# A change to a kernel

A Trainium2 kernel in raw Bass. Each change is traced through the code before it is run; then its result is given, and at the end why.

## The inputs

The reference program's inputs, by name, type and shape:

~~~text
x: float32 [6250, 128]
src: int32 [106250]
dst: int32 [106250]
edge_attr_128: float32 [106250, 128]
edge_weight: float32 [106250]
L0_gnn_W1: float32 [3, 128, 128]
L0_gnn_b1: float32 [3, 128]
L0_gnn_g1: float32 [3, 128]
L0_gnn_be1: float32 [3, 128]
L0_gnn_W2: float32 [3, 128, 128]
L0_gnn_b2: float32 [3, 128]
L0_gnn_gbn: float32 [2, 128]
L0_gnn_bbn: float32 [2, 128]
L1_gnn_W1: float32 [128, 128]
L1_gnn_b1: float32 [128]
L1_gnn_W2: float32 [128, 128]
L1_gnn_b2: float32 [128]
L2_gnn_W_l: float32 [128, 128]
L2_gnn_b_l: float32 [128]
L2_gnn_W_r: float32 [128, 128]
L2_gnn_gamma: float32 [128]
L2_gnn_beta: float32 [128]
L3_gnn_W_pool: float32 [128, 128]
L3_gnn_b_pool: float32 [128]
L3_gnn_W1_self: float32 [128, 128]
L3_gnn_W1_neigh: float32 [128, 128]
L3_gnn_b1: float32 [128]
L3_gnn_W2_self: float32 [128, 128]
L3_gnn_W2_neigh: float32 [128, 128]
L3_gnn_b2: float32 [128]
~~~

## The kernel

This version passes the check below. Parts that the changes do not touch are left out, as marked.

~~~python
import numpy as np
from contextlib import ExitStack
import concourse.bass as bass
from concourse import mybir
N = 6250
E = 106250
D = 128
GT = 8
G = 2 * -(-E // (2 * 128 * GT))
T = G * GT
EP = T * 128
GE = GT * 128
W = 128
NR = N + 150
BLK = 625
NBLK = N // BLK
TN = 125
TPB = BLK // TN
BIG = 3.0e38
CHUNK = -(-N // (G // 2))
MAX_PASS = 0
CPIECE = 1 << 22
CROW = 32000
CJ = 640
SUBJ = 5
NSUB = 10
NPAN = 4
HALF = 375
TW = SUBJ * BLK
NTURN = 4
KEYW = 8192.0
KRW = GE + 256
NEAR = 255
KRS = GE - 128 + NEAR
NWP = 3
ZPARTS = 5
ZEROS_AT = {"built": 5, "dense1": (1, 2) * 5, "taken1": 5, "dense2": (1, 0) * 5, "taken2": 10,
            "dense3": (1, 0) * 5, "taken3": 5}
WEIGH_AT = {2: (0,) + (5,) * 8 + (0,), 3: (4,) * 9 + (0,), 4: (6,) * 4 + (4,) + (0,) * 5}
BN_EPS = 1e-5
NORM_EPS = 1e-12
def build_program(nc, a, out):
    F32, I32, BF16 = mybir.dt.float32, mybir.dt.int32, mybir.dt.bfloat16
    ALU, ACT, AX = mybir.AluOpType, mybir.ActivationFunctionType, mybir.AxisListType
    ctx = ExitStack()
    with ctx:
        def sb(name, shape, dt=F32):
            return ctx.enter_context(nc.sbuf_tensor(name, shape, dt))
        def sem(name):
            return ctx.enter_context(nc.semaphore(name))
        table = nc.dram_tensor("table", [NR, D], F32).ap()
        start_penalty = nc.dram_tensor("start_penalty", [G, GE], F32).ap()
        key_rows = nc.dram_tensor("key_rows", [G, KRW], F32).ap()
        counts = nc.dram_tensor("counts", [NBLK + 1, CPIECE], BF16).ap()
        turned = nc.dram_tensor("turned", [NBLK, 128, NBLK * TW], BF16).ap()
        shares = nc.dram_tensor("shares", [NBLK + 1, CPIECE], F32).ap()
        shares_flat = shares.rearrange("c (e o) -> (c e) o", o=1)
        blank = nc.dram_tensor("blank", [128, 6400], F32).ap()
        share_rows = nc.dram_tensor("share_rows", [1, EP + 256], F32).ap()
        counts_flat = counts.rearrange("c (e o) -> (c e) o", o=1)
        X = sb("X", [128, N])
        HH = sb("HH", [128, 6400])
        AA = sb("AA", [128, 6400])
        BB = sb("BB", [128, 6400])
        H, A, B = HH[:, 0:N + W], AA[:, 0:N + W], BB[:, 0:N]
        DEG = sb("DEG", [128, N + W])
        WS = H
        PAN = sb("PAN", [128, 6400])
# ... lines 69 to 80 left out
        SSB = sb("SSB", [128, 2 * BLK])
        SS = [SSB[:, b * BLK:(b + 1) * BLK] for b in range(2)]
        ST = [sb(f"ST{b}", [128, TPB, D]) for b in range(2)]
# ... lines 84 to 152 left out
        near_w, near_k, same, before, behind = (BB[0:G, j * KRW:(j + 1) * KRW] for j in range(5))
# ... lines 154 to 157 left out
        KR = [BB[:, b * KRW:b * KRW + KRS] for b in range(2)]
        share_at = spare[:, :].bitcast(I32)
        share = dst_f
        KW = [[BB[:, (2 * b + j) * KRW:(2 * b + j) * KRW + KRS] for j in range(2)] for b in range(2)]
        share_key = BB[:, 4 * KRW:4 * KRW + T]
# ... lines 163 to 167 left out
        turn_tmp = [BB[:, j * T:(j + 1) * T] for j in range(3)]
        lo_gap = BB[:, 2560:2560 + T]
        lo_spare = BB[:, 2560 + T:2560 + 2 * T]
        hi_gap = BB[:, 2560 + 2 * T:2560 + 3 * T]
        key_e = BB[:, 2560 + 3 * T:2560 + 4 * T]
        equal_to = BB[:, 2560 + 4 * T:2560 + 4 * T + 384].bitcast(BF16)
        left = [AA[:, b * 640:(b + 1) * 640].rearrange("p (j f) -> p j f", f=D) for b in range(2)]
        PS = ctx.enter_context(nc.psum_tensor("PS", [128, 4096], F32))
        blk_ps = [PS[:, 1024 * b:1024 * b + BLK] for b in range(2)]
        row_ps = [PS[:, 2048 + 1024 * b:2048 + 1024 * b + TPB * 128] for b in range(2)]
        back_ps = [PS[:, 1024 * b:1024 * b + TPB * 128].rearrange("p (j n) -> p j n", j=TPB)[:, :, 0:TN]
                   for b in range(2)]
        dense_ps = [[PS[:, 1024 * b + 512 * h:1024 * b + 512 * h + n] for h, n in ((0, HALF), (1, BLK - HALF))]
                    for b in range(2)]
        degree_ps = [[PS[:, 2048 + 1024 * b + 512 * h:2048 + 1024 * b + 512 * h + n]
                      for h, n in ((0, HALF), (1, BLK - HALF))] for b in range(2)]
        turn_ps = [PS[:, 2048 + 512 * m:2048 + 512 * m + 320].bitcast(BF16).rearrange("p (k n) -> p k n", n=128)
                   for m in range(4)]
        unit_ps = [PS[:, 2048 + 512 * h:2048 + 512 * h + 4 * G].rearrange("p (k g) -> p k g", k=4) for h in range(2)]
        agg_ps = [PS[:, 512 * b:512 * b + W] for b in range(2)]
        extra_ps = [PS[:, 1024 + 512 * b:1024 + 512 * b + W] for b in range(2)]
        msg_ps = [PS[:, 1024:2048], PS[:, 3072:4096]]
        rev_ps = PS[:, 2048:3072]
        loaded_first = sem("loaded_first")
        loaded = sem("loaded")
        dve_chain = sem("dve_chain")
        const_ready = sem("const_ready")
        lohi_ps = sem("lohi_ps")
        lohi_done = sem("lohi_done")
        base_ps = sem("base_ps")
        setup_done = sem("setup_done")
        flag_ps = sem("flag_ps")
        flag_ready = sem("flag_ready")
        general_slots = sem("general_slots")
        general_full = sem("general_full")
        general_used = sem("general_used")
        pen_out = sem("pen_out")
        source_zero = sem("source_zero")
        zero_out = [sem(f"zero_out{b}") for b in range(2)]
        zeroed = sem("zeroed")
        plan_ready = sem("plan_ready")
        key_done = sem("key_done")
        key_out = sem("key_out")
        kr_in = [sem(f"kr_in{b}") for b in range(2)]
        kr_used = sem("kr_used")
        slot_chain = sem("slot_chain")
        place_chain = sem("place_chain")
        slot_ready = sem("slot_ready")
        counted = [sem(f"counted{b}") for b in range(2)]
        built = sem("built")
        split_chain = sem("split_chain")
        xp_ready = sem("xp_ready")
        panel_in = [sem(f"panel_in{u}") for u in range(NPAN)]
        panel_used = sem("panel_used")
        panel_summed = sem("panel_summed")
        places_free = sem("places_free")
        stage_ready = sem("stage_ready")
        turn_full = sem("turn_full")
        turn_taken = sem("turn_taken")
        turned_out = [sem(f"turned_out{u}") for u in range(NTURN)]
        in_diag = sem("in_diag")
        in_full = sem("in_full")
        in_kept = sem("in_kept")
        scale_diag = sem("scale_diag")
        scale_full = sem("scale_full")
        scale_kept = sem("scale_kept")
        near_in = sem("near_in")
        blank_out = sem("blank_out")
        blanked = [sem(f"blanked{c}") for c in range(NBLK)]
        shares_blank = sem("shares_blank")
        share_rows_out = sem("share_rows_out")
        kw_in = [sem(f"kw_in{b}") for b in range(2)]
        kw_used = sem("kw_used")
        share_ready = sem("share_ready")
        shares_out = sem("shares_out")
        wpanel_in = [sem(f"wpanel_in{u}") for u in range(NWP)]
        wpanel_used = sem("wpanel_used")
        unit_chain = sem("unit_chain")
        unit_rows = sem("unit_rows")
        unit_full = sem("unit_full")
        unit_kept = sem("unit_kept")
        dense_full = sem("dense_full")
        dense_taken = sem("dense_taken")
        rows_split = sem("rows_split")
        gathered = [sem(f"gathered{b}") for b in range(2)]
        sel_ready = sem("sel_ready")
        summed = sem("summed")
        floored = sem("floored")
        placed = sem("placed")
        pass_clear = sem("pass_clear")
        msg_full = sem("msg_full")
        pen_in = [sem(f"pen_in{b}") for b in range(2)]
        diag_ready = sem("diag_ready")
        scanned = sem("scanned")
        rev_full = sem("rev_full")
        rev_kept = sem("rev_kept")
        lin_src = sem("lin_src")
        lin_full = sem("lin_full")
        lin_taken = sem("lin_taken")
        aff_done = sem("aff_done")
        stats_done = sem("stats_done")
        bn_var = sem("bn_var")
        bn_sd = sem("bn_sd")
        bn_coef = sem("bn_coef")
        ss_ready = sem("ss_ready")
        ss_kept = sem("ss_kept")
        rows_full = sem("rows_full")
        rows_staged = sem("rows_staged")
        rows_out = [sem(f"rows_out{b}") for b in range(2)]
        row_measured = sem("row_measured")
        row_var = sem("row_var")
        row_rooted = sem("row_rooted")
        row_inverse = sem("row_inverse")
        row_chain = sem("row_chain")
        back_full = sem("back_full")
        sq_ready = sem("sq_ready")
        norm_full = sem("norm_full")
        length_chain = sem("length_chain")
        sd_ready = sem("sd_ready")
        scaled = sem("scaled")
        yT_kept = sem("yT_kept")
        tick = sb("tick", [128, 4])
        block = ctx.enter_context(nc.Block())
        def cols(i, b):
            return bass.ds(i * (2 * BLK) + b * BLK, BLK)
        def tiles(i, b, ahead=0):
            return bass.ds(i * (2 * GT) + (b + ahead) * GT, GT)
        def bc(col, n):
            return col.to_broadcast([128, n])
        def rows_written(eng, n):
            for b in range(2):
                eng.wait_ge(rows_out[b], 16 * (NBLK // 2) * n)
        def pool_gather(pool, q, source):
            for g in range(G):
                if q == MAX_PASS:
                    pool.wait_ge(msg_full, g + 1)
                else:
                    pool.wait_ge(summed, q * G + g + 1)
                for k in range(GT):
                    t = g * GT + k
                    nc.gpsimd.indirect_dma_start(
                        out=gbuf[g % 2][:, k, :], out_offset=None, in_=source,
                        in_offset=bass.IndirectOffsetOnAxis(ap=src_i[:, t:t + 1], axis=0),
                    ).then_inc(gathered[g % 2], 16)
        def q_sel(q):
            return q * (G + 1) - (1 if q > MAX_PASS else 0)
        def gathered_value(q, i):
            return i * (16 * GT) + 16 * GT * (1 + q * (G // 2))
        def piece(of, c):
            return of[bass.ds(c, 1), 0:128 * CROW].rearrange("a (p f) -> (a p) f", p=128)
        def load_panel(eng, n, of, i, b, s, also=None):
            u = b * NSUB + s
            need = i * (2 * NSUB) + (NBLK * NSUB * n + u + 1)
            if also is not None:
                need = eng.snap(need, min_val=1, max_val=NBLK * NSUB * (n + 1))
                eng.wait_ge(also, need)
            eng.wait_ge(panel_used, need)
            eng.dma_start(panel[u % NPAN].rearrange("p j d -> p (j d)"),
                          piece(of, i * 2 + b)[:, s * SUBJ * CJ:(s + 1) * SUBJ * CJ]).then_inc(panel_in[u % NPAN], 16)
        def sp_turned_panels(sp, n):
            with sp.Fori(0, NBLK // 2) as i:
                for b in range(2):
                    for s in range(NSUB):
                        u = b * NSUB + s
                        sp.wait_ge(panel_used, i * (2 * NSUB) + (NBLK * NSUB * n + u + 1))
                        sp.dma_start(turned_panel[u % NPAN],
                                     turned[bass.ds(i * 2 + b, 1), :, s * TW:(s + 1) * TW].rearrange("a p f -> (a p) f")
                                     ).then_inc(panel_in[u % NPAN], 16)
        def sp_panels(sp, n, of, also=None):
            with sp.Fori(0, NBLK // 2) as i:
                for b in range(2):
                    for s in range(NSUB):
                        load_panel(sp, n, of, i, b, s, also)
# ... lines 341 to 395 left out
        def keep_dense(act, n, i, b):
            act.wait_ge(dense_full, NBLK * n + i * 2 + (b + 1))
            for h, (lo, w) in enumerate(((0, HALF), (HALF, BLK - HALF))):
                at = bass.ds(i * (2 * BLK) + (b * BLK + lo), w)
                last = nc.scalar.activation(A[:, at], dense_ps[b][h], ACT.Copy)
            last.then_inc(dense_taken, 1)
        slices, known_blank = [0], [0]
        def blank_slices(act, n):
            while known_blank[0] < slices[0] // ZPARTS:
                act.wait_ge(blanked[known_blank[0]], 16 * ZPARTS)
                act.sem_inc(shares_blank, 1)
                known_blank[0] += 1
            for _ in range(n):
                c, q = divmod(slices[0], ZPARTS)
                act.dma_start(piece(shares, c)[:, q * 6400:(q + 1) * 6400], blank).then_inc(blanked[c], 16)
                slices[0] += 1
        loads_begun = [0]
        def share_loads(act, n):
            for g in range(loads_begun[0], loads_begun[0] + n):
                b = g % 2
                if g > 1:
                    act.wait_ge(kw_used, g - 1)
                for row, to in ((key_rows[g:g + 1, 1:1 + KRS], KW[b][0]),
                                (share_rows[0:1, g * GE + 1:g * GE + 1 + KRS], KW[b][1])):
                    act.dma_start(to, bass.AP(row.tensor, row.offset, [[1, 128], [1, KRS]])).then_inc(kw_in[b], 16)
            loads_begun[0] += n
        def shares_read(stages):
            return sum(sum(WEIGH_AT[m]) for m in stages)
        def keep_degrees(act, c):
            act.wait_ge(in_full, c + 1)
            for h, (lo, w) in enumerate(((0, HALF), (HALF, BLK - HALF))):
                last = nc.scalar.activation(DEG[:, c * BLK + lo:c * BLK + lo + w], degree_ps[c % 2][h], ACT.Copy)
            last.then_inc(in_kept, 1)
# ... lines 429 to 447 left out
        def zero_piece(act, c):
            zeros = SSB[:, 0:1000].bitcast(BF16).unsqueeze(1).to_broadcast([128, CROW // 2000, 2000])
            act.dma_start(counts[c:c + 1, 0:128 * CROW].rearrange("a (p r f) -> (a p) r f", p=128, f=2000),
                          zeros).then_inc(zero_out[c % 2], 16)
        def act_zero(act):
            for c in range(NBLK):
                act.wait_ge(zero_out[c % 2], 16 * (c // 2 + 1))
                act.sem_inc(zeroed, 1)
                if c + 1 < NBLK:
                    zero_piece(act, c + 1)
# ... lines 458 to 462 left out
            def loads(i, b, subs):
                for s in subs:
                    load_panel(act, 0, counts, i, b, s)
            def groups_done(i, b):
                need = act.value_load(gneed_i[0:1, bass.ds(i * 2 + b, 1)], min_val=1, max_val=G)
                act.wait_ge(built, need)
            def turn_panel(i, b, s):
                u = b * NSUB + s
                if not isinstance(i, int) or u >= NTURN:
                    act.wait_ge(turned_out[u % NTURN], i * (16 * 2 * NSUB // NTURN) + 16 * (u // NTURN))
                for t in range(TPB):
                    m = (u * TPB + t) % 4
                    act.wait_ge(turn_full, i * (2 * NSUB * TPB) + (u * TPB + t + 1))
                    nc.scalar.activation(stage[u % NTURN][0:TN, t, :, :], turn_ps[m][0:TN, :, 0:TN], ACT.Copy,
                                         accum_out=in_sums[:, s, bass.ds(i * (2 * TPB) + (b * TPB + t), 1)]
                                         ).then_inc(turn_taken, 1)
                act.sem_inc(panel_used, 1)
                act.wait_ge(turn_taken, i * (2 * NSUB * TPB) + (u * TPB + TPB + 4))
                act.dma_start(turned[s:s + 1, :, bass.ds(i * (2 * TW) + b * TW, TW)].rearrange("a p f -> (a p) f"),
                              stage[u % NTURN].rearrange("p t k n -> p (t k n)")).then_inc(turned_out[u % NTURN], 16)
            def chunk(i, b):
                groups_done(i, b)
                loads(i, b, range(NPAN))
                for s in range(NSUB):
                    turn_panel(i, b, s)
                    if s + NPAN < NSUB:
                        loads(i, b, (s + NPAN,))
                keep_dense(act, 0, i, b)
            act.wait_ge(stage_ready, 1)
            for b in range(2):
                chunk(0, b)
            with act.Fori(1, NBLK // 2) as i:
                for b in range(2):
                    chunk(i, b)
            act.wait_ge(dense_taken, NBLK + 2)
            act.wait_ge(places_free, 1)
            act.sem_inc(lin_src, NBLK)
            act.wait_ge(blank_out, 16)
            blank_slices(act, ZEROS_AT["built"])
        def sp_build(sp, late_loads):
            def keys_in(i, b):
                sp.wait_ge(kr_used, i * 2 + (b + 1))
                row = key_rows[bass.ds(i * 2 + b, 1), 1:1 + KRS]
                sp.dma_start(KR[b], bass.AP(row.tensor, row.offset, [[1, 128], [1, KRS]])).then_inc(kr_in[b], 16)
            sp.wait_ge(key_out, 16)
            for b in range(2):
                keys_in(0, b)
            late_loads()
            sp.dma_start(blank.rearrange("p (m f) -> p m f", m=8),
                         SSB[:, 0:800].unsqueeze(1).to_broadcast([128, 8, 800])).then_inc(blank_out, 16)
            for at in (0, EP + 128):
                sp.dma_start(share_rows[0:1, at:at + 128], SSB[0:1, 0:128]).then_inc(share_rows_out, 16)
            with sp.Fori(1, G // 2) as i:
                for b in range(2):
                    keys_in(i, b)
        def pool_build(pool):
            pool.wait_ge(plan_ready, 1)
            group = pool.alloc_register("count_group")
            pool.reg_mov(group, 1)
            with pool.Fori(0, G // 2) as i:
                for b in range(2):
                    g = pool.snap(group, min_val=1, max_val=G)
                    need = pool.value_load(zneed_i[0:1, bass.ds(i * 2 + b, 1)], min_val=1, max_val=NBLK)
                    pool.wait_ge(zeroed, need)
                    pool.wait_ge(slot_ready, g)
                    pool.reg_add(group, group, 1)
                    for k in range(GT):
                        nc.gpsimd.indirect_dma_start(
                            out=counts_flat, out_offset=bass.IndirectOffsetOnAxis(ap=idx_slot[b][:, k:k + 1], axis=0),
                            in_=val_slot[b][:, k:k + 1], in_offset=None).then_inc(counted[b], 16)
        def pool_shares(pool):
            need = pool.value_load(zneed_i[0:1, 0:1], min_val=1, max_val=NBLK)
            for g in range(G):
                pool.wait_ge(share_ready, g + 1)
                pool.wait_ge(shares_blank, need)
                need = pool.value_load(zneed_i[0:1, min(g + 1, G - 1):min(g + 1, G - 1) + 1], min_val=1, max_val=NBLK)
                for t in range(g * GT, (g + 1) * GT):
                    nc.gpsimd.indirect_dma_start(
                        out=shares_flat, out_offset=bass.IndirectOffsetOnAxis(ap=share_at[:, t:t + 1], axis=0),
                        in_=share[:, t:t + 1], in_offset=None).then_inc(shares_out, 16)
        places = [0]
        def placed_after(dve, ins):
            places[0] += 1
            ins.then_inc(place_chain, 1)
            dve.wait_ge(place_chain, places[0])
        def divided(dve, tmp, of, by, shift):
            tmp_i = tmp[2].bitcast(I32)
            placed_after(dve, nc.vector.tensor_scalar(tmp_i, of, 1.0 / by, shift, ALU.mult, ALU.subtract))
            placed_after(dve, nc.vector.tensor_copy(tmp[0], tmp_i))
            placed_after(dve, nc.vector.scalar_tensor_tensor(out=tmp[1], in0=tmp[0], scalar=-float(by), in1=of,
                                                     op0=ALU.mult, op1=ALU.add))
            placed_after(dve, nc.vector.scalar_tensor_tensor(out=tmp[0], in0=tmp[1], scalar=float(by), in1=tmp[0],
                                                     op0=ALU.is_ge, op1=ALU.add))
            placed_after(dve, nc.vector.scalar_tensor_tensor(out=tmp[1], in0=tmp[0], scalar=-float(by), in1=of,
                                                     op0=ALU.mult, op1=ALU.add))
        def dve_places(dve):
            divided(dve, tmp, dst_f[:, :], BLK, 0.4992)
            placed_after(dve, nc.vector.tensor_scalar(hi_gap, tmp[0], float(NBLK), float(CPIECE), ALU.subtract, ALU.mult))
            placed_after(dve, nc.vector.tensor_tensor(out=lo_gap, in0=tmp[1], in1=lo_spare, op=ALU.subtract))
            divided(dve, tmp, src_f[:, 0:T], TN, 0.496)
            placed_after(dve, nc.vector.scalar_tensor_tensor(out=lo_gap, in0=tmp[0], scalar=float(CJ), in1=lo_gap,
                                                     op0=ALU.mult, op1=ALU.add))
            placed_after(dve, nc.vector.scalar_tensor_tensor(out=lo_gap, in0=tmp[1], scalar=float(CROW), in1=lo_gap,
                                                     op0=ALU.mult, op1=ALU.add))
            placed_after(dve, nc.vector.scalar_tensor_tensor(out=key_e, in0=keyloc[:, 0:T], scalar=KEYW, in1=src_f[:, 0:T],
                                                     op0=ALU.mult, op1=ALU.add))
        def dve_late_plan(dve):
            placed_after(dve, nc.vector.tensor_tensor(
                out=under, in0=base_f.unsqueeze(1).to_broadcast([1, NBLK, G]),
                in1=limits[:, :].unsqueeze(2).to_broadcast([1, NBLK, G]), op=ALU.is_lt))
            placed_after(dve, nc.vector.tensor_reduce(out=gneed_f[:, :], in_=under, axis=AX.X, op=ALU.add))
            placed_after(dve, nc.vector.tensor_scalar(gneed_i[:, :], gneed_f[:, :], 1.0, None, ALU.max))
            placed_after(dve, nc.vector.tensor_copy(ident_h[:, :], ident[:, :]))
            dve.sem_inc(plan_ready, 1)
        def dve_share_places(dve):
            placed_after(dve, nc.vector.scalar_tensor_tensor(out=turn_tmp[0], in0=firsts[:, :], scalar=1000.0, in1=lo_gap,
                                                             op0=ALU.is_lt, op1=ALU.mult))
            placed_after(dve, nc.vector.scalar_tensor_tensor(out=turn_tmp[1], in0=firsts[:, :], scalar=1000.0, in1=hi_gap,
                                                             op0=ALU.is_lt, op1=ALU.mult))
            placed_after(dve, nc.vector.tensor_tensor(out=turn_tmp[2].bitcast(I32), in0=turn_tmp[0], in1=lo_spare,
                                                      op=ALU.add))
            placed_after(dve, nc.vector.tensor_scalar(turn_tmp[0].bitcast(I32), turn_tmp[1], float(NBLK * CPIECE), None,
                                                      ALU.add))
            placed_after(dve, nc.vector.tensor_tensor(out=share_at, in0=turn_tmp[2].bitcast(I32),
                                                      in1=turn_tmp[0].bitcast(I32), op=ALU.bitwise_or))
        def share_keys(dve, backs):
            if backs:
                dve.wait_ge(back_full, NBLK * backs + 2)
            placed_after(dve, nc.vector.scalar_tensor_tensor(out=share_key, in0=keyloc[:, 0:T], scalar=KEYW,
                                                             in1=src_i[:, 0:T], op0=ALU.mult, op1=ALU.add))
        shares_begun = [0]
        def dve_shares(dve, n):
            for g in range(shares_begun[0], shares_begun[0] + n):
                b = g % 2
                dve.wait_ge(kw_in[b], 32 * (g // 2 + 1))
                for k in range(GT):
                    t = g * GT + k
                    last = nc.vector.scalar_tensor_tensor(
                        out=share_junk[k], in0=KW[b][0][:, k * 128:k * 128 + NEAR], scalar=share_key[:, t:t + 1],
                        in1=KW[b][1][:, k * 128:k * 128 + NEAR], op0=ALU.is_equal, op1=ALU.mult,
                        accum_out=share[:, t:t + 1])
                last.then_inc(kw_used, 1)
                dve.wait_ge(kw_used, g + 1)
                dve.sem_inc(share_ready, 1)
            shares_begun[0] += n
        def split_rows(dve, n, rows, rest, i, b, at, taken, value):
            step = 2 * NBLK * n + i * 4 + 2 * b
            nc.vector.tensor_copy(xpart[0][0:TN, at, :], rows).then_inc(split_chain, 1)
            dve.wait_ge(split_chain, step + 1)
            nc.vector.tensor_tensor(out=rest, in0=rows, in1=xpart[0][0:TN, at, :], op=ALU.subtract).then_inc(taken, 1)
            dve.wait_ge(taken, value)
            nc.vector.tensor_copy(xpart[1][0:TN, at, :], rest).then_inc(split_chain, 1)
            dve.wait_ge(split_chain, step + 2)
            nc.vector.tensor_tensor(out=xpart[2][0:TN, at, :], in0=rest, in1=xpart[1][0:TN, at, :],
                                    op=ALU.subtract).then_inc(xp_ready, 1)
        def dve_split(dve, r):
            with dve.Fori(0, NBLK // 2) as i:
                for b in range(2):
                    dve.wait_ge(rows_staged, NBLK * r + i * 2 + (b + 3))
                    split_rows(dve, r + 1, ST[b][0:TN, :, :], left[b][0:TN, :, :], i, b,
                               bass.ds(i * (2 * TPB) + b * TPB, TPB), ss_kept, NBLK * r + i * 2 + (b + 3))
# ... lines 624 to 675 left out
            def step(n, ins):
                ins.then_inc(unit_chain, 1)
                dve.wait_ge(unit_chain, n)
# ... lines 679 to 694 left out
        def dve_keep_units(dve):
            dve.wait_ge(unit_full, 1)
            for h in range(2):
                last = nc.vector.tensor_copy(ew[:, 0:T].rearrange("p (g k) -> p k g", k=GT)[:, 4 * h:4 * h + 4, :],
                                             unit_ps[h])
            last.then_inc(unit_kept, 1)
        def pe_units(pe):
            pe.wait_ge(unit_rows, 1)
            for k in range(GT):
                last = nc.tensor.transpose(unit_ps[k // 4][:, k % 4, :], unit_w[:, k * 128:(k + 1) * 128], ident[0:G, 0:G])
            last.then_inc(unit_full, 1)
# ... lines 706 to 734 left out
            def scale(i, b):
                nc.vector.tensor_tensor(
                    out=scale_mat[b], in0=ident[0:TN, 0:TN].unsqueeze(1).to_broadcast([TN, TPB, TN]),
                    in1=rdeg[0:TN, bass.ds(i * (2 * TPB) + b * TPB, TPB)].unsqueeze(2).to_broadcast([TN, TPB, TN]),
                    op=ALU.mult).then_inc(scale_diag, 1)
            def mean(i, b):
                dve.wait_ge(scale_kept, i * 2 + (b + 3))
                dve.wait_ge(panel_used, NPAN + NBLK * NSUB * 3 + i * (2 * NSUB) + (b + 1) * NSUB)
                for h, (lo, w) in enumerate(((0, HALF), (HALF, BLK - HALF))):
                    at = bass.ds(i * (2 * BLK) + (b * BLK + lo), w)
                    last = nc.vector.tensor_tensor(out=A[:, at], in0=A[:, at], in1=dense_ps[b][h], op=ALU.mult)
                last.then_inc(yT_kept, 1)
# ... lines 747 to 755 left out
        def dve_in_mean(dve):
            share_keys(dve, 2)
            for c in range(NBLK):
                dve_shares(dve, WEIGH_AT[4][c])
                dve.wait_ge(panel_used, NPAN + NBLK * NSUB * 4 + (c + 1) * NSUB)
                degree_mean(dve, c)
            dve.wait_ge(lin_src, 4 * NBLK)
        def degree_mean(dve, c):
            for h, (lo, w) in enumerate(((0, HALF), (HALF, BLK - HALF))):
                at = slice(c * BLK + lo, c * BLK + lo + w)
                last = nc.vector.tensor_tensor(out=A[:, at], in0=DEG[:, at], in1=dense_ps[c % 2][h], op=ALU.mult)
            last.then_inc(lin_src, 1)
        def dve_weighted(dve):
            for c in range(NBLK):
                dve.wait_ge(wpanel_used, (c + 1) * NSUB)
                degree_mean(dve, c)
            dve.wait_ge(lin_src, 6 * NBLK)
# ... lines 773 to 785 left out
        def act_scales(act):
            act.wait_ge(xp_ready, 4 * NBLK)
            for c in range(NBLK):
                act.wait_ge(scale_full, c + 1)
                for h, (lo, w) in enumerate(((0, HALF), (HALF, BLK - HALF))):
                    last = nc.scalar.activation(A[:, c * BLK + lo:c * BLK + lo + w], degree_ps[c % 2][h], ACT.Copy)
                last.then_inc(scale_kept, 1)
                blank_slices(act, ZEROS_AT["dense3"][c])
                share_loads(act, WEIGH_AT[3][c])
            blank_slices(act, ZEROS_AT["taken3"])
        def act_shares(act):
            for c in range(NBLK):
                if c == 1:
                    blank_slices(act, 0)
                share_loads(act, WEIGH_AT[4][c])
            act.wait_ge(kw_used, G)
        def pe_max(pe, q):
            def weigh(i, b):
                pe.wait_ge(gathered[b], gathered_value(q, i))
                pe.wait_ge(diag_ready, i * 2 + (b + 1))
                pe.wait_ge(scanned, i * 2 + (b + 1))
                for k in range(GT):
                    last = nc.tensor.matmul(msg_ps[b][:, k * 128:(k + 1) * 128], gbuf[b][:, k, :],
                                            diag[:, k, :], start=True, stop=True)
                last.then_inc(msg_full, 1)
# ... lines 811 to 835 left out
            def diagonals(i, b):
                act.wait_ge(msg_full, i * 2 + (b + 2))
                for k in range(GT):
                    last = nc.scalar.activation(diag[:, k, :], ident[:, :], ACT.Copy,
                                                scale=ew[:, bass.ds(i * (2 * GT) + (b * GT + k), 1)])
                last.then_inc(diag_ready, 1)
            def keep(i, b):
                act.wait_ge(rev_full, i * 2 + (b + 1))
                act.wait_ge(summed, MAX_PASS * G + i * 2 + (b + 2))
                nc.scalar.activation(scan_rows_flat, rev_ps, ACT.Copy).then_inc(rev_kept, 1)
# ... lines 846 to 854 left out
        def invert(dve, array, floor, n, i=None):
            part = array[:, 0:N] if i is None else array[:, bass.ds(i * CHUNK, CHUNK)]
            ins = nc.vector.tensor_scalar(part, part, floor, None, ALU.max)
            if i is None:
                dve.drain()
            else:
                ins.then_inc(floored, 1)
                dve.wait_ge(floored, n * (G // 2) + i + 1)
                nc.vector.tensor_copy(tick[:, 3:4], tick[:, 2:3])
            nc.vector.reciprocal(part, part)
            if i is None:
                dve.drain()
# ... lines 867 to 890 left out
        def sp_max(sp):
            with sp.Fori(0, G // 2) as i:
                for b in range(2):
                    sp.wait_ge(scanned, i * 2 + (b + 1))
                    sp.dma_start(pen[b], start_penalty[bass.ds(i * 2 + b, 1), :].to_broadcast([128, GE])
                                 ).then_inc(pen_in[b], 16)
        def block_matmul(ps, left, src, i, b, start, stop):
            nc.tensor.matmul(ps[:, 0:512], left, src[:, bass.ds(i * (2 * BLK) + b * BLK, 512)],
                             start=start, stop=stop)
            return nc.tensor.matmul(ps[:, 512:BLK], left,
                                    src[:, bass.ds(i * (2 * BLK) + (b * BLK + 512), BLK - 512)],
                                    start=start, stop=stop)
        def pe_linear(pe, n, terms, after_src=None, free=None):
            with pe.Fori(0, NBLK // 2) as i:
                for b in range(2):
                    if after_src is not None:
                        pe.wait_ge(after_src[0], after_src[1] + i * 2 + (b + 1))
                    if free is not None:
                        pe.wait_ge(free[0], free[1])
                    pe.wait_ge(lin_taken, NBLK * n + i * 2 + (b + 1))
                    for j, (w, src) in enumerate(terms):
                        last = block_matmul(blk_ps[b], wt[w], src, i, b, j == 0, j == len(terms) - 1)
                    last.then_inc(lin_full, 1)
            pe.wait_ge(lin_taken, NBLK * (n + 1) + 2)
        def act_linear(act, n, func, bias, dst):
            with act.Fori(0, NBLK // 2) as i:
                for b in range(2):
                    act.wait_ge(lin_full, NBLK * n + i * 2 + (b + 1))
                    nc.scalar.activation(dst[:, cols(i, b)], blk_ps[b], func, bias=vec[bias]).then_inc(lin_taken, 1)
# ... lines 920 to 933 left out
        def act_linear_rows(act, n, r, func, bias):
            def block_of(i, b):
                act.wait_ge(lin_full, NBLK * n + i * 2 + (b + 1))
                act.wait_ge(rows_full, NBLK * r + i * 2 + (b + 1))
                nc.scalar.activation(SS[b][:, :], blk_ps[b], func, bias=vec[bias]).then_inc(ss_ready, 1)
            in_pairs(act, block_of, lambda i, b: act_row(act, r, i, b))
            act.sem_inc(lin_taken, NBLK)
        def pe_linear_rows(pe, n, r, w, src):
            def block_of(i, b):
                pe.wait_ge(ss_ready, NBLK * r - 1 + i * 2 + b)
                block_matmul(blk_ps[b], wt[w], src, i, b, True, True).then_inc(lin_full, 1)
            def row_of(i, b):
                pe_row(pe, r, i, b)
            in_pairs(pe, block_of, row_of)
            pe.wait_ge(rows_staged, NBLK * (r + 1) + 2)
        def act_affine(act, m, src, dst=None, ss=None):
            act.wait_ge(bn_coef, m + 1)
            if ss is None:
                with act.Fori(0, NBLK // 2) as i:
                    for b in range(2):
                        nc.scalar.activation(dst[:, cols(i, b)], src[:, cols(i, b)], ACT.Relu, bias=cf[:, 4:5],
                                             scale=cf[:, 3:4]).then_inc(aff_done, 1)
                return
            def block_of(i, b):
                act.wait_ge(rows_full, NBLK * ss + i * 2 + (b + 1))
                act.wait_ge(ss_kept, NBLK * ss + i * 2 + (b + 1))
                nc.scalar.activation(SS[b][:, :], src[:, cols(i, b)], ACT.Relu, bias=cf[:, 4:5],
                                     scale=cf[:, 3:4]).then_inc(ss_ready, 1)
            in_pairs(act, block_of, lambda i, b: act_row(act, ss, i, b))
        def dve_stats(dve, n, s, src):
            with dve.Fori(0, NBLK // 2) as i:
                for b in range(2):
                    dve.wait_ge(lin_taken, NBLK * n + i * 2 + (b + 3))
                    for h, (lo, w) in enumerate(((0, 313), (313, 312))):
                        nc.vector.bn_stats(stats[:, bass.ds(i * 4 + (2 * b + h), 1), :].rearrange("p a s -> p (a s)"),
                                           src[:, bass.ds(i * (2 * BLK) + (b * BLK + lo), w)]
                                           ).then_inc(stats_done, 1)
        def dve_batchnorm(dve, m, gamma, beta):
            dve.wait_ge(stats_done, 2 * NBLK * (m + 1))
            nc.vector.bn_aggr(mv[:, :], stats[:, :, :].rearrange("p a s -> p (a s)")).then_inc(bn_var, 1)
            dve.wait_ge(bn_sd, m + 1)
            link(dve, nc.vector.reciprocal(cf[:, 1:2], cf[:, 0:1]))
            link(dve, nc.vector.tensor_tensor(out=cf[:, 3:4], in0=cf[:, 1:2], in1=vec[gamma], op=ALU.mult))
            link(dve, nc.vector.tensor_tensor(out=cf[:, 2:3], in0=cf[:, 3:4], in1=mv[:, 0:1], op=ALU.mult))
            nc.vector.tensor_tensor(out=cf[:, 4:5], in0=vec[beta], in1=cf[:, 2:3],
                                    op=ALU.subtract).then_inc(bn_coef, 1)
        def act_batchnorm(act, m):
            act.wait_ge(bn_var, m + 1)
            nc.scalar.activation(cf[:, 0:1], mv[:, 1:2], ACT.Sqrt, bias=eps_bn[:, :]).then_inc(bn_sd, 1)
        def pe_row(pe, r, i, b):
            pe.wait_ge(ss_ready, NBLK * r + i * 2 + (b + 1))
            pe.wait_ge(rows_staged, NBLK * r + i * 2 + (b + 1))
            for j in range(TPB):
                last = nc.tensor.transpose(row_ps[b][0:TN, j * 128:(j + 1) * 128],
                                           SS[b][:, j * TN:(j + 1) * TN], ident[:, :])
            last.then_inc(rows_full, 1)
        def pe_rows(pe, r):
            with pe.Fori(0, NBLK // 2) as i:
                for b in range(2):
                    pe_row(pe, r, i, b)
            pe.wait_ge(rows_staged, NBLK * (r + 1) + 2)
        def act_row(act, r, i, b):
            act.wait_ge(rows_full, NBLK * r + i * 2 + (b + 3))
            if r or not isinstance(i, int) or i:
                act.wait_ge(rows_out[b], 16 * (NBLK // 2) * r + i * 16)
            nc.scalar.activation(ST[b][0:TN, :, :], row_ps[b][0:TN, :].rearrange("p (j f) -> p j f", j=TPB),
                                 ACT.Copy).then_inc(rows_staged, 1)
        def sp_keep_rows(sp, r):
            with sp.Fori(0, NBLK // 2) as i:
                for b in range(2):
                    sp.wait_ge(rows_staged, NBLK * r + i * 2 + (b + 3))
                    sp.dma_start(h_rows[0:TN, bass.ds(i * (2 * TPB) + b * TPB, TPB), :], ST[b][0:TN, :, :]
                                 ).then_inc(rows_out[b], 16)
        def load_wpanel(sp, u):
            c, p = divmod(u, NSUB)
            sp.dma_start(wpanel[u % NWP].rearrange("p j d -> p (j d)"),
                         piece(shares, c)[:, p * SUBJ * CJ:(p + 1) * SUBJ * CJ]).then_inc(wpanel_in[u % NWP], 16)
        def sp_first_wpanels(sp):
            sp.wait_ge(shares_out, 16 * T)
            sp.wait_ge(summed, G + 2)
            for u in range(NWP):
                load_wpanel(sp, u)
        def sp_wpanels(sp):
            for u in range(NWP, NBLK * NSUB):
                sp.wait_ge(wpanel_used, u - NWP + 1)
                load_wpanel(sp, u)
        def sp_rows(sp, r, where):
            with sp.Fori(0, NBLK // 2) as i:
                for b in range(2):
                    sp.wait_ge(rows_staged, NBLK * r + i * 2 + (b + 3))
                    sp.dma_start(where[cols(i, b), :].rearrange("(j p) f -> p j f", p=TN),
                                 ST[b][0:TN, :, :]).then_inc(rows_out[b], 16)
        def dve_rownorm(dve, k, r, term, after, twice=False, by_length=False, pieces=None):
            def add(i, b):
                dve.wait_ge(after[0], after[1] + i * 2 + (b + 1))
                dve.wait_ge(rows_full, NBLK * r + i * 2 + (b + 1))
                if by_length:
                    ins = nc.vector.tensor_copy(SS[b][:, :], term[:, cols(i, b)])
                elif twice:
                    ins = nc.vector.scalar_tensor_tensor(out=SS[b][:, :], in0=X[:, cols(i, b)], scalar=2.0,
                                                         in1=term[:, cols(i, b)], op0=ALU.mult, op1=ALU.add)
                else:
                    ins = nc.vector.tensor_tensor(out=SS[b][:, :], in0=X[:, cols(i, b)],
                                                  in1=term[:, cols(i, b)], op=ALU.add)
                ins.then_inc(ss_ready, 1)
            def normalize(i, b):
                dve.wait_ge(rows_full, NBLK * r + i * 2 + (b + 3))
                for j in range(TPB):
                    last = nc.vector.bn_stats(row_stats[0:TN, b, j, :], row_ps[b][0:TN, j * 128:(j + 1) * 128])
                last.then_inc(row_measured, 1)
                dve.wait_ge(row_measured, NBLK * k + i * 2 + (b + 1))
                nc.vector.tensor_copy(tick[:, 3:4], tick[:, 2:3])
                for j in range(TPB):
                    last = nc.vector.bn_aggr(row_mv[0:TN, b, j, :], row_stats[0:TN, b, j, :])
                if by_length:
                    mean, var = row_mv[0:TN, b, :, 0], row_mv[0:TN, b, :, 1]
                    last.then_inc(row_chain, 1)
                    dve.wait_ge(row_chain, i * 6 + (3 * b + 1))
                    nc.vector.tensor_tensor(out=mean, in0=mean, in1=mean, op=ALU.mult).then_inc(row_chain, 1)
                    dve.wait_ge(row_chain, i * 6 + (3 * b + 2))
                    last = nc.vector.tensor_tensor(out=var, in0=var, in1=mean, op=ALU.add)
                last.then_inc(row_var, 1)
                dve.wait_ge(row_rooted, NBLK * k + i * 2 + (b + 1))
                nc.vector.tensor_copy(tick[:, 3:4], tick[:, 2:3])
                if by_length:
                    nc.vector.tensor_scalar(row_sd[0:TN, b, :], row_sd[0:TN, b, :], NORM_EPS, None,
                                            ALU.max).then_inc(row_chain, 1)
                    dve.wait_ge(row_chain, i * 6 + (3 * b + 3))
                    nc.vector.tensor_copy(tick[:, 3:4], tick[:, 2:3])
                nc.vector.reciprocal(row_sd[0:TN, b, :], row_sd[0:TN, b, :]).then_inc(row_inverse, 1)
                dve.wait_ge(row_inverse, NBLK * k + i * 2 + (b + 1))
                dve.wait_ge(rows_out[b], 16 * (NBLK // 2) * r + i * 16)
                if r < 7:
                    dve.wait_ge(back_full, NBLK * k + i * 2 + (b + 1))
                for j in range(TPB):
                    row = row_ps[b][0:TN, j * 128:(j + 1) * 128]
                    if by_length:
                        last = nc.vector.tensor_scalar(ST[b][0:TN, j, :], row, row_sd[0:TN, b, j:j + 1], 0.0,
                                                       ALU.mult, ALU.max)
                    else:
                        last = nc.vector.tensor_scalar(ST[b][0:TN, j, :], row, row_mv[0:TN, b, j, 0:1],
                                                       row_sd[0:TN, b, j:j + 1], ALU.subtract, ALU.mult)
                last.then_inc(rows_staged, 1)
                if pieces is not None:
                    done = (pieces - 2) * NBLK + i * 2 + (b + 1)
                    dve.wait_ge(rows_staged, NBLK * r + i * 2 + (b + 3))
                    split_rows(dve, pieces, ST[b][0:TN, :, :], left[b][0:TN, :, :], i, b,
                               bass.ds(i * (2 * TPB) + b * TPB, TPB), rows_split, done)
            in_pairs(dve, add, normalize)
        def act_rownorm(act, k, r, into=None, by_length=False):
            def root(i, b):
                act.wait_ge(row_var, NBLK * k + i * 2 + (b + 1))
                nc.scalar.activation(row_sd[0:TN, b, :], row_mv[0:TN, b, :, 1], ACT.Sqrt,
                                     bias=zero_c[0:TN, :] if by_length else eps_bn[0:TN, :],
                                     scale=float(D) if by_length else 1.0).then_inc(row_rooted, 1)
            def keep(i, b):
                act.wait_ge(back_full, NBLK * k + i * 2 + (b + 3))
                nc.scalar.activation(into[:, cols(i, b)].rearrange("p (j n) -> p j n", j=TPB), back_ps[b],
                                     ACT.Copy).then_inc(ss_kept, 1)
            in_pairs(act, root, keep if r < 7 else lambda i, b: None)
        def pe_rownorm(pe, k, r, kept=0):
            def back(i, b):
                pe.wait_ge(rows_staged, NBLK * r + i * 2 + (b + 3))
                pe.wait_ge(ss_kept, NBLK * kept + i * 2 + (b + 1))
                for j in range(TPB):
                    last = nc.tensor.transpose(back_ps[b][:, j, :], ST[b][0:TN, j, :], ident[0:TN, 0:TN])
                last.then_inc(back_full, 1)
            in_pairs(pe, lambda i, b: pe_row(pe, r, i, b), back if r < 7 else lambda i, b: None)
            if r < 7:
                pe.wait_ge(ss_kept, NBLK * (kept + 1) + 2)
        def act_squares(act):
            with act.Fori(0, NBLK // 2) as i:
                for b in range(2):
                    act.wait_ge(lin_taken, 5 * NBLK + i * 2 + (b + 3))
                    nc.scalar.activation(A[:, cols(i, b)], B[:, cols(i, b)], ACT.Square).then_inc(sq_ready, 1)
            with act.Fori(0, NBLK // 2) as i:
                for b in range(2):
                    act.wait_ge(norm_full, i * 2 + (b + 1))
                    act.wait_ge(scaled, i * 2 + (b + 1))
                    nc.scalar.activation(SS[b][:, :], blk_ps[b], ACT.Sqrt, bias=zero_c[:, :]).then_inc(sd_ready, 1)
        def pe_squares(pe):
            with pe.Fori(0, NBLK // 2) as i:
                for b in range(2):
                    pe.wait_ge(sq_ready, i * 2 + (b + 1))
                    pe.wait_ge(sd_ready, i * 2 + (b + 1))
                    block_matmul(blk_ps[b], ones[:, :], A, i, b, True, True).then_inc(norm_full, 1)
            pe.wait_ge(sd_ready, NBLK + 2)
# ... lines 1121 to 1133 left out
        def dve_times(dve, dst, other, op, tell, after=None):
            with dve.Fori(0, NBLK // 2) as i:
                for b in range(2):
                    if after is not None:
                        dve.wait_ge(after[0], after[1] + i * 2 + (b + 1))
                    nc.vector.tensor_tensor(out=dst[:, cols(i, b)], in0=dst[:, cols(i, b)],
                                            in1=other[:, cols(i, b)], op=op).then_inc(tell, 1)
        def dve_keep(dve, r):
            with dve.Fori(0, NBLK // 2) as i:
                for b in range(2):
                    dve.wait_ge(ss_ready, NBLK * r + i * 2 + (b + 1))
                    nc.vector.tensor_copy(A[:, cols(i, b)], SS[b][:, :]).then_inc(ss_kept, 1)
            dve.wait_ge(ss_kept, NBLK * (r + 1) + 2)
        chained = [0]
        def link(dve, ins):
            chained[0] += 1
            ins.then_inc(dve_chain, 1)
            dve.wait_ge(dve_chain, chained[0])
        def pool_general(pool, n, source):
            slots = pool.alloc_register(f"general_slots{n}")
            pool.reg_mov(slots, 3 * T * n + 3)
            with pool.Fori(0, T // 2) as i:
                for b in range(2):
                    pool.wait_ge(general_slots, pool.snap(slots, min_val=3, max_val=21 * T))
                    pool.reg_add(slots, slots, 3)
                    nc.gpsimd.indirect_dma_start(
                        out=gbuf[b][:, 0, :], out_offset=None, in_=source,
                        in_offset=bass.IndirectOffsetOnAxis(ap=idx_slot[b][:, 0:1], axis=0),
                    ).then_inc(gathered[b], 16)
        def pe_general(pe, n):
            with pe.Fori(0, T // 2) as i:
                for b in range(2):
                    pe.wait_ge(gathered[b], 16 * (T // 2) * n + i * 16 + 16)
                    nc.tensor.matmul(agg_ps[b], gbuf[b][:, 0, :], sel[b][:, 0, :], start=True, stop=True)
                    nc.tensor.matmul(extra_ps[b], bc(col_slot[b][:, 0:1], 128), ident[:, :],
                                     start=True, stop=True).then_inc(general_full, 1)
            pe.wait_ge(general_used, T * (n + 1))
# ... lines 1171 to 1203 left out
        def either(eng, usual, general):
            with eng.If(flag[eng] == 0):
                usual()
            with eng.Else():
                general()
        def load_flag(eng):
            eng.wait_ge(flag_ready, 1)
            flag[eng] = eng.snap(eng.value_load(flag_i[0:1, 0:1], min_val=0, max_val=1))
# ... lines 1212 to 1220 left out
            def late_loads():
                for dst, src in ((AA[:, :], a["x_rows"]), (src_i[:, :], a["src_t"]), (ew[:, :], a["ew_t"]),
                                 (weights[:, :, :], a["weights"]), (vectors[:, :], a["vectors"])):
                    sp.dma_start(dst, src).then_inc(loaded, 16)
                sp.dma_start(start_penalty, row_pen).then_inc(pen_out, 16)
                sp.dma_start(table[N:NR, :].rearrange("(p r) f -> p (r f)", p=75),
                             SSB[0:75, 0:2 * D]).then_inc(pen_out, 16)
            def usual(sp):
                sp_build(sp, late_loads)
                for b in range(2):
                    sp.sem_inc(rows_out[b], 16 * (NBLK // 2) * 5)
                for u in range(NTURN):
                    sp.wait_ge(turned_out[u], 16 * NBLK * NSUB // NTURN)
                sp.dma_start(X[:, :], a["x_t"]).then_inc(loaded, 16)
                sp_panels(sp, 1, counts, also=panel_summed)
                sp.wait_ge(panel_summed, 2 * NBLK * NSUB + NPAN)
                sp_panels(sp, 2, counts)
                sp_turned_panels(sp, 3)
                sp_panels(sp, 4, counts)
            def general(sp):
                late_loads()
                sp.dma_start(X[:, :], a["x_t"]).then_inc(loaded, 16)
                for r in range(5):
                    sp_rows(sp, r, table)
# ... lines 1245 to 1448 left out
            def general_mean():
                dve_general(dve, 4, a["dst_flat"], src_i, extra=WS, extra_cols=ew)
                dve_times(dve, A, DEG, ALU.mult, lin_src)
# ... lines 1452 to 1457 left out
            def general_max():
                dve_general(dve, 5, a["dst_flat"], src_i, scale=ew, maximum=True)
                invert(dve, WS, NORM_EPS, 1)
                dve_times(dve, A, WS, ALU.mult, lin_src)
            def usual_max():
                dve_max(dve, MAX_PASS, clears)
                dve.sem_inc(lin_src, NBLK)
            either(dve, usual_max, general_max)
            dve_rownorm(dve, 3, 6, B, after=(lin_taken, 10 * NBLK + 2), by_length=True)
            def general_weighted():
                dve_general(dve, 6, a["dst_flat"], src_i, scale=ew)
                nc.vector.tensor_tensor(out=A[:, 0:N], in0=A[:, 0:N], in1=WS[:, 0:N], op=ALU.mult)
                dve.drain()
                dve_times(dve, A, DEG, ALU.mult, lin_src)
# ... lines 1472 to 1521 left out
WEIGHTS = {
# ... lines 1523 to 1530 left out
VECTORS = {
# ... lines 1532 to 1537 left out
def kernel(**inputs):
    import concourse.bacc as bacc
    from concourse.bass_utils import run_bass_kernel_spmd
    def edges(x, tiles, pad):
        flat = np.full(tiles * 128, pad, x.dtype)
        flat[:x.size] = x
        return np.ascontiguousarray(flat.reshape(tiles, 128).T)
    def by_partition(x):
        rows = np.zeros((128, N // TN, D), x.dtype)
        rows[:TN] = x.reshape(N // TN, TN, D).transpose(1, 0, 2)
        return rows.reshape(128, -1)
    def with_edges(flat, before, after):
        long = np.concatenate([np.full(128, before, flat.dtype), flat, np.full(128, after, flat.dtype)])
        return np.ascontiguousarray(np.stack([long[g * GE:g * GE + KRW] for g in range(G)]))
# ... lines 1552 to 1575 left out
    handles = {n: nc.dram_tensor(f"in_{n}", v.shape, mybir.dt.from_np(v.dtype), kind="ExternalInput").ap()
               for n, v in arrays.items()}
    out = nc.dram_tensor("out", (N, D), mybir.dt.float32, kind="ExternalOutput").ap()
# ... lines 1579 to 1581 left out
~~~

## The check

Each version is built for the chip and then run in the instruction-level simulator with its race detector on. The run must end, and the outputs must be finite and agree with the reference within bounds. A version can fail by a data race, a semaphore race, a deadlock, NaN or inf, wrong values, a read of memory that it has not written, or a refusal by the build. The simulator fills memory that was never written with NaN and refuses most reads of bytes that still belong to an earlier tile.

## Change 1, to the kernel above

~~~diff
--- before.py
+++ after.py
@@ -239,7 +239,7 @@
         kw_in = [sem(f"kw_in{b}") for b in range(2)]
         kw_used = sem("kw_used")
         share_ready = sem("share_ready")
-        shares_out = sem("shares_out")
+        shares_out = [sem(f"shares_out{b}") for b in range(2)]
         wpanel_in = [sem(f"wpanel_in{u}") for u in range(NWP)]
         wpanel_used = sem("wpanel_used")
         unit_chain = sem("unit_chain")
@@ -537,9 +537,11 @@
                 pool.wait_ge(shares_blank, need)
                 need = pool.value_load(zneed_i[0:1, min(g + 1, G - 1):min(g + 1, G - 1) + 1], min_val=1, max_val=NBLK)
                 for t in range(g * GT, (g + 1) * GT):
+                    if t > 1:
+                        pool.wait_ge(shares_out[t % 2], 16 * (t // 2))
                     nc.gpsimd.indirect_dma_start(
                         out=shares_flat, out_offset=bass.IndirectOffsetOnAxis(ap=share_at[:, t:t + 1], axis=0),
-                        in_=share[:, t:t + 1], in_offset=None).then_inc(shares_out, 16)
+                        in_=share[:, t:t + 1], in_offset=None).then_inc(shares_out[t % 2], 16)
         places = [0]
         def placed_after(dve, ins):
             places[0] += 1
@@ -1009,7 +1011,8 @@
             sp.dma_start(wpanel[u % NWP].rearrange("p j d -> p (j d)"),
                          piece(shares, c)[:, p * SUBJ * CJ:(p + 1) * SUBJ * CJ]).then_inc(wpanel_in[u % NWP], 16)
         def sp_first_wpanels(sp):
-            sp.wait_ge(shares_out, 16 * T)
+            for b in range(2):
+                sp.wait_ge(shares_out[b], 16 * T // 2)
             sp.wait_ge(summed, G + 2)
             for u in range(NWP):
                 load_wpanel(sp, u)
~~~

### Trace

1. Hunks in order.
 - Semaphores: `shares_out` changes from one semaphore to a list of two, `shares_out0` and `shares_out1`.
 - `pool_shares`: for `t > 1` a new Pool wait `pool.wait_ge(shares_out[t % 2], 16 * (t // 2))` stands before each scatter, and the scatter increments `shares_out[t % 2]` by 16. It touches DRAM `shares` and SBUF `share`, `share_at`, with addresses unchanged.
 - `sp_first_wpanels`: the wait for `16 * T` becomes two waits for `16 * T // 2`.

2. Constants. `-(-106250 // 2048)` is 52, so G = 104, T = 832, EP = 106496. T is even, so each parity owns 416 scatters.

3. Is there room for one more semaphore? Counting the printed declarations, with `blanked` as 10, `panel_in` 4, `turned_out` 4, `wpanel_in` 3 and the pairs as 2, gives 122 before and 123 after. The Trainium skill's overview gives 256 per NeuronCore. Some of the 256 on the core are reserved, and one more than the 122 before likely still fits.

4. First trips on Pool, g = 0. `share_ready >= 1` and `shares_blank >= need` come first, then `need` is reloaded.
 - t = 0 and t = 1 have no new wait; they add 16 to `shares_out[0]` and `shares_out[1]`.
 - t = 2 waits `shares_out[0] >= 16`; only scatter 0 has been issued on it.
 - t = 3 waits `shares_out[1] >= 16`; only scatter 1 feeds it.
 - t = 4 waits `shares_out[0] >= 32`, which needs scatters 0 and 2.

5. Middle and last trips. t = 416 waits `shares_out[0] >= 3328`; the earlier even t are 0 to 414, 208 scatters, 208 * 16 = 3328. t = 831 waits `shares_out[1] >= 6640`; the earlier odd t are 1 to 829, 415 scatters, 6640. Each threshold is exactly the whole of what has been issued on that semaphore, so it can be met.

6. Can partial completions of two DMAs meet one of these waits? The skill's DMA page warns that two transfers sharing a semaphore can fill each other's count. Before scatter t is issued, the prior same-parity ones total `16 * (t // 2)`, so the wait needs all of their increments. Afterwards only scatter t is in flight on that semaphore, and its opposite-parity neighbour counts elsewhere. No alternative set of increments reaches the value.

7. Can the Pool wait close a cycle? The awaited DMAs are already issued, and their own preconditions, `share_ready` and `shares_blank`, were waited for on Pool before issue. DMA engines do not wait on semaphores. DVE's `dve_shares` waits only on `kw_in` and its own `kw_used`; ACT's `blank_slices` waits on `blanked`, and `share_loads` waits on `kw_used`. None of these printed producers waits for `shares_out` or for Pool, so a slower Pool does not hold back what feeds it. Later Pool work, such as the gathers leading to `summed`, starts later but still starts.

8. Final read. SP waits both semaphores for `16 * T // 2`, evaluated as 13312 // 2 = 6656 = 416 * 16. That demands every scatter of both parities. `load_wpanel` reads `piece(shares, c)` only afterwards, and later panels are on the same SP stream, behind these waits. Would one parity have sufficed? The loop takes both, so it does not arise. `summed >= G + 2` stays as before.

9. Scatter source and offsets. `share[:, t:t + 1]` is written by `dve_shares`, and `share_ready` is raised after `kw_used >= g + 1`, that is after all eight columns. `share_at` comes from `dve_share_places`, whose scatter columns are unchanged. Blank pieces written by ACT are ordered by `shares_blank` before the group. The new waits only add order between scatters, so no writer pair loses its order.

10. Register neighbour: `need` is loaded for the next group before the scatter loop. The inserted waits use immediates, since `t` is a Python integer, and write no register. `pool.wait_ge(shares_blank, need)` of the next group sees the same value. The last load uses index `G - 1`, unchanged.

11. Stale uses of the name: a list passed to `wait_ge` or `then_inc` would be refused. The printed uses are the declaration, the scatter and the SP wait, all converted. `pe_weighted`, `dve_unit_weights`, `ends` and the calling lines are partly left out; no printed line shows another use.

12. Weighing. The riskiest access is the SP load of `piece(shares, c)` after the split completion count. It is closed by `sp.wait_ge(shares_out[b], 16 * T // 2)` over both b, at 6656 each. The Pool thresholds are all exact totals of earlier issued scatters, with no cycle and no ambiguity. The forecast is that this version passes.

Verdict before the run: it passes the check (chance of passing: 95 in 100).

### Result

The version passed the check. It also gave the right result on a Trainium2 chip.

## Why change 1 passed

A near version failed with a semaphore race:

~~~text
SemaphoreRace: Pool (I-1568) waits for semaphore $170 shares_out >= 16, which can be met by Pool (I-1562) (incremented it to 16) and also by Pool (I-1565) (incremented it to 32): on hardware the wait may pass after either.
~~~

From that version to this one:

~~~diff
--- before.py
+++ after.py
@@ -240,5 +240,5 @@
         kw_used = sem("kw_used")
         share_ready = sem("share_ready")
-        shares_out = sem("shares_out")
+        shares_out = [sem(f"shares_out{b}") for b in range(2)]
         wpanel_in = [sem(f"wpanel_in{u}") for u in range(NWP)]
         wpanel_used = sem("wpanel_used")
@@ -539,8 +539,8 @@
                 for t in range(g * GT, (g + 1) * GT):
                     if t > 1:
-                        pool.wait_ge(shares_out, 16 * (t - 1))
+                        pool.wait_ge(shares_out[t % 2], 16 * (t // 2))
                     nc.gpsimd.indirect_dma_start(
                         out=shares_flat, out_offset=bass.IndirectOffsetOnAxis(ap=share_at[:, t:t + 1], axis=0),
-                        in_=share[:, t:t + 1], in_offset=None).then_inc(shares_out, 16)
+                        in_=share[:, t:t + 1], in_offset=None).then_inc(shares_out[t % 2], 16)
         places = [0]
         def placed_after(dve, ins):
@@ -1012,5 +1012,6 @@
                          piece(shares, c)[:, p * SUBJ * CJ:(p + 1) * SUBJ * CJ]).then_inc(wpanel_in[u % NWP], 16)
         def sp_first_wpanels(sp):
-            sp.wait_ge(shares_out, 16 * T)
+            for b in range(2):
+                sp.wait_ge(shares_out[b], 16 * T // 2)
             sp.wait_ge(summed, G + 2)
             for u in range(NWP):
~~~

The change lets Pool run at most two share scatters ahead, so each new wait comes while DMA completions are still arriving. The risk is a wait that the wrong completion can meet.

In the near version one `shares_out` served all scatters. At t = 2, `pool.wait_ge(shares_out, 16 * (t - 1))` asks for 16 while scatters 0 and 1 both add 16. The message names this: I-1568 waits for 16, which I-1562 or I-1565 can supply. The skill's DMA page gives the same rule: two DMAs in flight on one semaphore can fill each other's count.

Here `pool.wait_ge(shares_out[t % 2], 16 * (t // 2))` asks for all that was issued on that parity: 16 at t = 2 from scatter 0 alone, 3328 at t = 416 from 208 scatters, 6640 at t = 831 from 415. The scatter of the other parity counts elsewhere, so only one DMA is ever in flight per semaphore.

The end holds too: SP waits for `16 * T // 2` = 6656 on both semaphores, which needs 416 scatters of each parity before `load_wpanel` reads `shares`.

The trace in hindsight. The forecast was right. Step 6 decided it: each threshold needs every earlier increment on its own parity, the property that the near version lacked. Steps 4 and 5 supply the counts, and step 8 the final total.



Step 7's remark that later Pool gathers still start rests on the left-out calling order, and step 11 on left-out functions where another use of `shares_out` could stand. The pass settles both doubts for the simulator, and the separate chip run gave the right result.

To carry over. When a change throttles DMAs with a wait on their completion semaphore, check at each wait that the threshold equals the total of all increments issued on that semaphore so far, apart from any that are ordered after the increments it counts. If a newer DMA is also in flight on it and its increment is not so ordered, a lower threshold is ambiguous, and one semaphore per in-flight slot removes that.
